# A change to a kernel

A Trainium2 kernel in raw Bass for eight cores. Each change is traced through the code before it is run; then its result is given, and at the end why.

## The inputs

The reference program's inputs, by name, type and shape, before any split over the cores:

~~~text
x: float32 [8, 128, 512]
ctx_4096: float32 [8, 128, 512]
mask_BxSxS2_bk0: bool [8, 128, 128]
L0_attn_q_codes: int32 [512, 4096]
L0_attn_q_scales: float32 [4, 4096]
L0_attn_k_codes: int32 [512, 1024]
L0_attn_k_scales: float32 [4, 1024]
L0_attn_v_codes: int32 [512, 1024]
L0_attn_v_scales: float32 [4, 1024]
L0_attn_o_codes: int32 [4096, 512]
L0_attn_o_scales: float32 [32, 512]
L0_xattn_position_bias: float32 [32, 128, 128]
L0_xattn_ln_weight: float32 [512]
L0_xattn_w_q: float32 [4096, 512]
L0_xattn_w_k: float32 [4096, 512]
L0_xattn_w_v: float32 [4096, 512]
L0_xattn_w_out: float32 [512, 4096]
L0_ffn_gate_w: float32 [8, 512]
L0_ffn_lora_A: float32 [8, 64, 512]
L0_ffn_lora_B: float32 [8, 512, 64]
L1_attn_Wq: float32 [512, 512]
L1_attn_Wk: float32 [512, 128]
L1_attn_Wv: float32 [512, 128]
L1_attn_Wo: float32 [512, 512]
L1_xattn_Wq: float32 [512, 4096]
L1_xattn_bq: float32 [4096]
L1_xattn_Wkv: float32 [512, 2048]
L1_xattn_bkv: float32 [2048]
L1_xattn_Wo: float32 [4096, 512]
L1_xattn_bo: float32 [512]
L1_ffn_weight: float32 [512, 512]
L1_ffn_bias: float32 [512]
L1_ffn_lora_A: float32 [3, 16, 512]
L1_ffn_lora_B: float32 [3, 512, 16]
L1_ffn_lora_start_indices: int32 [4]
~~~

## The kernel

This version passes the check below. Parts that the changes do not touch are left out, as marked.

~~~python
from contextlib import ExitStack
import numpy as np
import concourse.bass as bass
from concourse import mybir
F32 = mybir.dt.float32
F32R = mybir.dt.float32r
I32 = mybir.dt.int32
U8 = mybir.dt.uint8
ALU = mybir.AluOpType
ACT = mybir.ActivationFunctionType
AX = mybir.AxisListType
CORES = 8
S = 128
D = 512
KT = D // 128
NH, HD = 32, 128
G = 4
STEPS = NH // G
NKV = 8
HW1 = D // NH
E, RANK = 8, 64
ADAPTERS, AR = 3, 16
EPS = 1e-5
MASKED = -1e30
HI, LO = 0, 1
TILE = 512
BLOCK = KT * TILE
RAW_SLOTS = 5
SPLIT_SLOTS = 5
NARROW_LAG = 3
BCAST_AHEAD = 3
SELFATT, CROSS0, NARROW, CROSS1 = 0, 1, 2, 3
NORM_OF = {SELFATT: 0, CROSS0: 1, "moe": 2, NARROW: 3, CROSS1: 4, "ffn": 5}
LATE_KV = {0: "k", 1: "v"}
# ... lines 35 to 54 left out
def block_order():
    def steps(layer):
        return [block for s in range(STEPS + 2) for block in step_blocks(layer, s)]
    return ([(SELFATT, "k", 0), (SELFATT, "v", 0)] + steps(SELFATT) + [(CROSS0, "k", 1)] + steps(CROSS0)
            + [("moe", "a", 0), (CROSS1, "k", 1), ("moe", "b", 0), (NARROW, "q", 0), (CROSS1, "v", 0), (NARROW, "o", 0)]
            + steps(CROSS1) + [("ffn", "w", 0)])
ORDER = block_order()
BLOCKS = len(ORDER)
NUMBER = {block: n for n, block in enumerate(ORDER)}
CODE_NUMBER = {}
for _n, _block in enumerate(ORDER):
    if _block[0] == SELFATT:
        CODE_NUMBER[_n] = len(CODE_NUMBER)
CODE_BLOCKS = list(CODE_NUMBER)
CODE_END = max(CODE_NUMBER) + 1
SCALE_ROWS = 64
assert len(CODE_NUMBER) * KT <= 2 * SCALE_ROWS
EARLY_ROWS = [9, 13, 19, 6 * KT]
CODE_ROWS = KT * len(CODE_NUMBER)
def rows_until(n):
    if n + 1 < len(EARLY_ROWS):
        return EARLY_ROWS[n + 1]
    return KT * len([m for m in CODE_NUMBER if m <= n + BCAST_AHEAD])
def pool_tiles(n):
    return 0 if n in CODE_NUMBER else 2
POOL_TILES = [(n, t) for n in range(BLOCKS) for t in range(pool_tiles(n))]
POOL_LOW_BEFORE = [sum(pool_tiles(m) for m in range(n)) for n in range(BLOCKS + 1)]
SPLIT_BEFORE = [sum(m not in CODE_NUMBER for m in range(n)) for n in range(BLOCKS + 1)]
def as_f32(ap):
    return ap.bitcast(F32)
def nothing(*_):
    pass
def product(pe, out, stationary, moving, first, last, each=nothing, between=nothing):
    for kt in range(KT):
        each(HI, kt)
        for part in (HI, LO):
            pe.matmul(out, stationary(HI, kt), moving(part, kt), start=first and kt == 0 and part == HI, stop=False,
                      skip_group_check=True)
    between()
    for kt in range(KT):
        each(LO, kt)
        done = pe.matmul(out, stationary(LO, kt), moving(HI, kt), start=False, stop=last and kt == KT - 1,
                         skip_group_check=True)
    return done
def product_f32(pe, out, stationary, moving, first, last, each=nothing, between=nothing):
    for kt in range(KT):
        each(kt)
        if kt == KT // 2:
            between()
        done = pe.matmul(out, stationary(kt), moving(kt), start=first and kt == 0, stop=last and kt == KT - 1,
                         skip_group_check=True)
    return done
def heads4(ap):
    return ap.rearrange("p (h k) -> p h k", h=G)
def split_end(task):
    n = NUMBER[task]
    end = n + BCAST_AHEAD + 1
    beyond = SPLIT_SLOTS - BCAST_AHEAD
    return min(end + min(max(end + 1 - CODE_END, 0) // 2, beyond), BLOCKS)
class WeightStream:
    def __init__(self, nc, ctx, dram):
        self.dram = dram
        self.raw = ctx.enter_context(nc.sbuf_tensor("weights_raw", [128, RAW_SLOTS, BLOCK], F32))
        self.split = ctx.enter_context(nc.sbuf_tensor("weights_split", [128, SPLIT_SLOTS, 2, BLOCK], F32R))
        self.loaded = [[ctx.enter_context(nc.semaphore(f"block_loaded{i}_{half}")) for half in range(2)]
                       for i in range(RAW_SLOTS)]
        def sem(name):
            return ctx.enter_context(nc.semaphore(name))
        self.dequantized = sem("tile_dequantized")
# ... lines 124 to 127 left out
        self.next = {"load": 0, "high": 0, "pool": 0, "dve": 0}
    def _take(self, who, end):
        first = self.next[who]
        self.next[who] = max(first, end)
        return range(first, end)
    def raw_tiles(self, n, a, z):
        return self.raw[:, n % RAW_SLOTS, a * TILE:z * TILE]
    def split_tiles(self, n, part, a, z):
        return self.split[:, n % SPLIT_SLOTS, part, a * TILE:z * TILE]
    def wait_loaded(self, eng, n, half):
        eng.wait_ge(self.loaded[n % RAW_SLOTS][half], 16 * (n // RAW_SLOTS + 1))
    def load(self, sp, end):
        for n in self._take("load", end):
            layer, kind, i = ORDER[n]
            for half in range(2):
                a, z = KT // 2 * half, KT // 2 * (half + 1)
                old = n - RAW_SLOTS
                if old in CODE_NUMBER:
                    sp.wait_ge(self.used, old + 1)
                elif old >= 0:
                    if pool_tiles(old) > a:
                        sp.wait_ge(self.pool_low, POOL_LOW_BEFORE[old] + min(pool_tiles(old), z))
                    if pool_tiles(old) < z:
                        sp.wait_ge(self.dve_low, SPLIT_BEFORE[old] + 1)
                to = self.raw_tiles(n, a, z)
                if n in CODE_NUMBER:
                    to = to.bitcast(I32)
                sp.dma_start(to, self.dram[layer, kind][i, :, a * TILE:z * TILE]).then_inc(self.loaded[n % RAW_SLOTS][half], 16)
    def high(self, act, end, hold=0):
        half = KT // 2
        for unit in self._take("high", 2 * end - hold):
            n, h = unit // 2, unit % 2
            if n in CODE_NUMBER:
                continue
            if h == 0:
                if n >= SPLIT_SLOTS:
                    act.wait_ge(self.used, n - SPLIT_SLOTS + 1)
            self.wait_loaded(act, n, h)
            act.activation(self.split_tiles(n, HI, half * h, half * (h + 1)),
                           self.raw_tiles(n, half * h, half * (h + 1)), ACT.Copy).then_inc(self.high_done, 1)
    def low_gpsimd(self, pool, end, hold=0):
        for unit in self._take("pool", POOL_LOW_BEFORE[end] - hold):
            n, t = POOL_TILES[unit]
            pool.wait_ge(self.high_done, 2 * SPLIT_BEFORE[n] + 1 + t // 2)
            pool.tensor_tensor(self.split_tiles(n, LO, t, t + 1), self.raw_tiles(n, t, t + 1),
                               as_f32(self.split_tiles(n, HI, t, t + 1)), ALU.subtract).then_inc(self.pool_low, 1)
    def low_vector(self, dve, end):
        for n in self._take("dve", end):
            if n in CODE_NUMBER:
                continue
            a = pool_tiles(n)
            dve.wait_ge(self.high_done, 2 * SPLIT_BEFORE[n] + 2)
            dve.tensor_tensor(self.split_tiles(n, LO, a, KT), self.raw_tiles(n, a, KT),
                              as_f32(self.split_tiles(n, HI, a, KT)), ALU.subtract).then_inc(self.dve_low, 1)
    def wait_ready(self, pe, n):
        pe.wait_ge(self.pool_low, POOL_LOW_BEFORE[n + 1])
        pe.wait_ge(self.dve_low, SPLIT_BEFORE[n + 1])
    def wait_dequantized(self, pe, n, t):
        pe.wait_ge(self.dequantized, KT * CODE_NUMBER[n] + t + 1)
    def tile(self, n, t, part):
        return self.split_tiles(n, part, t, t + 1)
def decoder(nc, a, out):
    with ExitStack() as ctx:
        def sb(name, shape, dt=F32):
            return ctx.enter_context(nc.sbuf_tensor(name, shape, dt))
        def sem(name):
            return ctx.enter_context(nc.semaphore(name))
        stream = WeightStream(nc, ctx, a["blocks"])
# ... lines 196 to 206 left out
        qT, kT_step = sb("qT", [128, G, S]), sb("kT_step", [128, G, S])
# ... lines 208 to 226 left out
        head_mask = sb("head_mask", [128, 3, G, S])
# ... lines 228 to 231 left out
        small_raw = sb("small_raw", [128, KT, 2 * 128 + E + ADAPTERS * AR])
# ... lines 233 to 240 left out
        bias_o, bias_ffn = sb("bias_o", [128, D]), sb("bias_ffn", [128, D])
        (prob, key, rest, share0, share1, shares, rank_first) = (sb(n, [128, E]) for n in (
            "prob", "key", "rest", "share0", "share1", "shares", "rank_first"))
        best0, best1, neg_top, total, inverse, best_key = (sb(n, [128, 1]) for n in (
            "best0", "best1", "neg_top", "total", "inverse", "best_key"))
        hidden = direct
        narrow_k_products = masked_scores[:, 0:128], masked_scores[:, 128:256]
        n_starts = a["starts"].shape[0]
        up_w = sb("up_w", [ADAPTERS * AR, D])
        starts_i, starts_f = sb("starts_i", [128, n_starts], I32), sb("starts_f", [128, n_starts])
        batch_number = sb("batch_number", [128, 1])
        begun, begun_count = sb("begun", [128, n_starts]), sb("begun_count", [128, 1])
        adapter_number, adapter_on = sb("adapter_number", [128, ADAPTERS]), sb("adapter_on", [128, ADAPTERS])
        down, downT = sb("down", [128, ADAPTERS * AR]), probsT[0:ADAPTERS * AR, 0:S]
        banks = {n: ctx.enter_context(nc.psum_tensor(n, [128, TILE], F32)) for n in (
            "y_bank", "proj0_bank", "proj1_bank", "turn0_bank", "turn1_bank", "score_bank", "probsT_bank", "outT_bank")}
        y_bank, proj0, proj1, turn0, turn1, score0, probsT_bank, outT_bank = (b[:] for b in banks.values())
        early_rows = rows_until(NUMBER[SELFATT, "q", 1] - 1)
        def bcast_bank(r):
            free = (proj1, turn1, outT_bank, probsT_bank) if r < early_rows else (proj1, turn1)
            return free[r % len(free)]
        def bcast_before(r):
            same = [old + 1 for old in range(r) if bcast_bank(old) is bcast_bank(r)]
            return same[-1] if same else 0
        norm_banks = (turn0, score0)
        gate = probsT_bank[:, 0:E]
        def slot(layer, s):
            return s % (3 if layer == NARROW else 2)
        TAILS = ((CROSS0, STEPS - 1), (CROSS1, STEPS - 1))
        HALVES = ((0, range(G // 2)), (1, range(G // 2, G)))
        def parts(layer, s):
            return HALVES if (layer, s) in TAILS else ((1, range(G)),)
        def query_parts(layer, s):
            return HALVES if (layer, s) == (CROSS1, 0) else ((1, range(G)),)
        def cols_of(heads):
            return slice(heads.start * S, heads.stop * S)
        def is_second_half(layer, s, part):
            return (layer, s) in TAILS and part == 1
        def probs_slot(layer, s):
            return (probs[:, 0], probs[:, 1], masked_scores[:])[slot(layer, s)]
        def turned_probs(layer, s, part=1):
            if layer == NARROW and s % 2:
                return y_bank, q_tok[:]
            return turn0 if is_second_half(layer, s, part) else probsT_bank, probsT[:]
        def score_bank(layer, s, part=1):
            if layer == NARROW:
                return (score0, turn1, proj0)[slot(layer, s)]
            return turn1 if is_second_half(layer, s, part) else score0
        def query_bank(layer, s, part=1):
            return turn1 if part == 1 and len(query_parts(layer, s)) > 1 else turn0
        def attend_bank(layer, s, part=1):
            return score0 if is_second_half(layer, s, part) else outT_bank
        x_loaded, ident_loaded, context_loaded = sem("x_loaded"), sem("ident_loaded"), sem("context_loaded")
        scales_loaded = [sem(f"scales_loaded{i}") for i in range(2)]
        rope_loaded, tables_loaded, rows_loaded = sem("rope_loaded"), sem("tables_loaded"), sem("rows_loaded")
        small_loaded, causal_loaded, bias_v_loaded = sem("small_loaded"), sem("causal_loaded"), sem("bias_v_loaded")
        head_bias_loaded = [sem(f"head_bias_loaded{i}") for i in range(3)]
        stats_step, centered_ready, norm_turned = sem("norm_step"), sem("centered_ready"), sem("norm_turned")
        half_set = sem("half_set")
        mean_ready, squares_ready = sem("first_mean_ready"), sem("first_squares_ready")
        radicand_ready, factor_ready, rstd_ready = sem("radicand_ready"), sem("factor_ready"), sem("rstd_ready")
        xT_high, xT_ready = sem("xT_high"), sem("xT_ready")
        x_biased = sem("x_biased")
        scales_high, scales_ready, choice_ready = sem("scales_high"), sem("scales_ready"), sem("choice_ready")
        bcast_done = sem("scale_broadcast")
        context_high, context_ready = sem("context_high"), sem("context_ready")
        small_high, small_ready = sem("small_high"), sem("small_ready")
        mask_ready, head_mask_ready = sem("mask_ready"), sem("head_mask_ready")
        causal_ready = sem("causal_ready")
        act_read, dve_read = sem("projection_read_scalar"), sem("projection_read_vector")
        rotated, keys_rotated = sem("rotated"), sem("narrow_keys_rotated")
        q_turned, q_ready = sem("q_turned"), sem("qT_ready")
        k_turned, k_ready = sem("k_turned"), sem("kT_ready")
        scored, biased, maxed, exped = sem("scored"), sem("scores_masked"), sem("row_max"), sem("exped")
        inverted, probs_ready = sem("sum_inverted"), sem("probs_ready")
        probs_turned, probsT_ready, attended = sem("probs_turned"), sem("probsT_ready"), sem("attended")
        outT_high, outT_ready = sem("outT_high"), sem("outT_ready")
        kv1_done, kv1_ready = sem("kv1_done"), sem("kv1_ready")
        gated, gate_exped, gate_step = sem("gated"), sem("gate_exped"), sem("gate_step")
        narrow_out_ready, narrow_out_turned = sem("narrow_out_ready"), sem("narrow_out_turned")
        hidden_ready = sem("hidden_scaled")
        down_done, down_ready, down_turned, downT_ready = (sem(n) for n in (
            "down_done", "down_ready", "down_turned", "downT_ready"))
        adapter_step, numbers_set = sem("adapter_step"), sem("numbers_set")
        y_done, y_stored, out_ready = sem("y_done"), sem("y_stored"), sem("out_ready")
        tasks = [b for b in ORDER if b[1] in "qkv" and b[0] != "moe"]
        def reader(task):
            layer, kind, _ = task
            if layer in (SELFATT, NARROW):
                return "act" if kind == "v" else "dve"
            return "dve" if kind == "v" else "act"
        def bank_of(task):
            layer, kind, i = task
            if layer == NARROW or layer == SELFATT and kind == "q":
                return proj0
            if layer == SELFATT:
                return score0 if (kind, i) == ("v", 0) else y_bank
            if layer == CROSS0:
                return (proj0, proj1)[[t for t in tasks if t[0] == CROSS0].index(task) % 2]
            return proj1 if kind in "kv" and task != (CROSS1, "v", 1) else (proj0, proj1)[i % 2 if kind == "q" else 0]
# ... lines 341 to 344 left out
        def wait_read(eng, task):
            eng.wait_ge(act_read if reader(task) == "act" else dve_read, read_count[task])
        def bank_before(task):
            before = [t for t in tasks[:tasks.index(task)] if t[0] == task[0] and bank_of(t) is bank_of(task)]
            return before[-1] if before else None
        def at(layer, s, part=1):
            return STEPS * layer + s + 1 + sum(tail < (layer, s) for tail in TAILS) + is_second_half(layer, s, part)
        first_of_norm = {(SELFATT, "k", 0), (CROSS0, "q", 0), (NARROW, "q", 0), (CROSS1, "q", 0)}
        def q_turns(layer, s, part=1):
            if layer <= CROSS0:
                return STEPS * layer + s + 1
            return 2 * STEPS + 1 + (s + 1 + part if layer == CROSS1 and s == 0 else s + 2 if layer == CROSS1 else 0)
        def outs(layer, s=0, part=1):
            if layer == "moe":
                return at(CROSS0, STEPS - 1) + 1
            if layer == NARROW:
                return outs("moe") + 1
            return at(layer, s, part) - (STEPS - 2) * (layer == CROSS1)
        def lows(layer, s=0, part=1):
            return outs(layer, s, part) - STEPS
        def at_wide(layer, s, part=1):
            return at(layer, s, part) - STEPS * (layer > NARROW)
        def inversions(layer, s, part=1):
            padded = 0 if layer == SELFATT else at(*((layer, s, part) if layer == CROSS0 else TAILS[0])) - STEPS
            return at_wide(layer, s, part) + padded
        K_TURNS = {}
        for task in tasks:
            if task[1] == "k":
                K_TURNS[task] = len(K_TURNS) + 1
        NARROW_K_TURN = len(K_TURNS) + 1
        ROTATIONS = {}
        for task in [t for t in tasks if t[0] == SELFATT and t[1] in "kq"] + [(NARROW, "q", 0)]:
            ROTATIONS[task] = len(ROTATIONS) + 1
        block = ctx.enter_context(nc.Block())
        tables = [(ln_weight, "ln_weight"), (mask_bytes, "mask"), (cos1, "cos1"), (sin1, "sin1"), (kv_rows, "kv_rows"),
                  (bias_q, "bias_q"), (bias_k, "bias_k"), (up_w, "ffn_up"), (batch_number, "batch_number")]
        rows = [(bias_o, "bias_o"), (bias_ffn, "bias_ffn"), (starts_i, "starts")]
        @block.sync
        def _(sp):
            def load(end):
                stream.load(sp, end)
            sp.dma_start(ident[:], a["ident"]).then_inc(ident_loaded, 16)
            sp.dma_start(scales_raw[:, 0, :], a["scales0"][0]).then_inc(scales_loaded[0], 16)
            sp.dma_start(x[:], a["x"]).then_inc(x_loaded, 16)
            load(2)
            for to, name in ((cos0, "cos0"), (sin0, "sin0")):
                sp.dma_start(to[:], a[name]).then_inc(rope_loaded, 16)
            load(RAW_SLOTS)
            sp.dma_start(causal_raw[:], a["causal"]).then_inc(causal_loaded, 16)
            load(RAW_SLOTS + 2)
            sp.dma_start(scales_raw[:, 1, :], a["scales0"][1]).then_inc(scales_loaded[1], 16)
            load(RAW_SLOTS + 3)
            for to, name in tables:
                sp.dma_start(to[:], a[name]).then_inc(tables_loaded, 16)
            load(2 * RAW_SLOTS + 1)
            for to, name in rows:
                sp.dma_start(to[:], a[name].partition_broadcast(128)).then_inc(rows_loaded, 16)
            sp.dma_start(masked_scores[:], a["contextT"]).then_inc(context_loaded, 16)
            sp.dma_start(small_raw[:], a["small"]).then_inc(small_loaded, 16)
            for s in range(STEPS):
                load(NUMBER[CROSS0, "v", s])
                if s >= 3:
                    sp.wait_ge(biased, s - 3 + 1)
                sp.dma_start(head_mask[:, s % 3], a["position_bias"][s]).then_inc(head_bias_loaded[s % 3], 16)
                if s == 5:
                    sp.wait_ge(small_ready, 1)
                    sp.dma_start(bias_v, a["bias_v"].partition_broadcast(128)).then_inc(bias_v_loaded, 16)
            load(BLOCKS)
            for half in range(2):
                cols = slice(half * D // 2, (half + 1) * D // 2)
                sp.wait_ge(out_ready, half + 1)
                sp.dma_start(out[:, cols], x[:, cols]).then_inc(y_stored, 16)
            sp.wait_ge(y_stored, 32)
        @block.tensor
        def _(pe):
            def broadcast_row(r):
                if r % SCALE_ROWS == 0:
                    pe.wait_ge(choice_ready, 1)
                    pe.wait_ge(scales_ready, r // SCALE_ROWS + 1)
                if bcast_before(r) > 0:
                    pe.wait_ge(stream.dequantized, bcast_before(r))
                row = r % SCALE_ROWS
                pe.matmul(bcast_bank(r), row_choice[:, row:row + 1].broadcast_to([128, 128]),
                          scales[:, r // SCALE_ROWS, :], start=True, stop=True).then_inc(bcast_done, 1)
            def turn(bank, tok, last_inc, heads=range(G)):
                for h in heads:
                    last = pe.transpose(bank[:, h * 128:(h + 1) * 128], tok[:, h * 128:(h + 1) * 128], ident[:])
                last.then_inc(last_inc, 1)
            def broadcast_between(n, kt):
                if n < CODE_END:
                    first, end = rows_until(n - 1), rows_until(n)
                    for r in range(first + (end - first) * kt // 4, first + (end - first) * (kt + 1) // 4):
                        broadcast_row(r)
            def stay_busy(products):
                for _ in range(products):
                    pe.matmul(proj0, identR[:], causal4[:].rearrange("p h k -> p (h k)"), start=True, stop=True)
# ... lines 441 to 453 left out
            def wait_input(number, kt):
                if kt % 2 == 0:
                    pe.wait_ge(xT_high, 2 * number + kt // 2 + 1)
            def wait_input_low(number):
                pe.wait_ge(xT_ready, 2 * number)
            def project(task, between=nothing):
# ... lines 460 to 465 left out
                if layer == SELFATT:
                    def each_code(kt):
                        broadcast_between(n, kt)
                        if fresh:
                            wait_input(NORM_OF[layer], kt)
                        stream.wait_dequantized(pe, n, kt)
                    product_f32(pe, bank_of(task), lambda kt: xT_whole[:, kt, :], lambda kt: stream.raw_tiles(n, kt, kt + 1),
                                True, True, each_code, between).then_inc(used, 1)
                    return
                stream.wait_ready(pe, n)
                if task == (CROSS0, "k", 0):
                    pe.wait_ge(context_ready, 1)
                if task == (CROSS0, "v", 0):
                    pe.wait_ge(stream.dequantized, KT * len(CODE_NUMBER))
                src = contextT if kind in "kv" and layer in (CROSS0, CROSS1) else xT
                def each(part, kt):
                    if part == HI:
                        broadcast_between(n, kt)
                    if fresh and part == HI:
                        wait_input(NORM_OF[layer], kt)
                def before_low():
                    if fresh:
                        wait_input_low(NORM_OF[layer])
                    between()
                product(pe, bank_of(task), lambda p, kt: src[:, p, kt, :], lambda p, kt: stream.tile(n, kt, p),
                        True, True, each, before_low).then_inc(used, 1)
            def output(layer, s, between):
# ... lines 493 to 495 left out
                if layer == SELFATT:
                    def each_code(h):
                        broadcast_between(n, h)
                        if h == 0:
                            pe.wait_ge(outT_high, outs(layer, s))
                        stream.wait_dequantized(pe, n, h)
                    product_f32(pe, y_bank, lambda h: outT_whole[:, h * 128:(h + 1) * 128],
                                lambda h: stream.raw_tiles(n, h, h + 1), s == 0, s == STEPS - 1, each_code, between)\
                        .then_inc(used, 1)
                    return
                stream.wait_ready(pe, n)
                def each(part, h):
                    for half, heads in parts(layer, s):
                        if h == heads.start:
                            pe.wait_ge(*((outT_high, outs(layer, s, half)) if part == HI else (outT_ready, lows(layer, s, half))))
                product(pe, y_bank, lambda p, h: outT[:, p, h * 128:(h + 1) * 128], lambda p, h: stream.tile(n, h, p),
                        s == 0, s == STEPS - 1, each, between).then_inc(used, 1)
            def turn_probs(layer, s):
                for part, heads in parts(layer, s):
                    if layer == NARROW:
                        pe.wait_ge(exped, at(layer, s))
                    else:
                        pe.wait_ge(probs_ready, at_wide(layer, s, part))
                    turn(turned_probs(layer, s, part)[0], probs_slot(layer, s), probs_turned, heads)
# ... lines 520 to 571 left out
            def turn_q(layer, s):
                if layer == SELFATT:
                    pe.wait_ge(rotated, ROTATIONS[layer, "q", s])
                    if s == 0:
                        pe.wait_ge(k_ready, K_TURNS[layer, "k", 0])
                for part, heads in query_parts(layer, s):
                    if layer != SELFATT:
                        pe.wait_ge(act_read, read_count[layer, "q", s] - 1 + part)
                    turn(query_bank(layer, s, part), q_tok, q_turned, heads)
            def turn_k(task):
                layer, _, i = task
                if layer == SELFATT:
                    pe.wait_ge(rotated, ROTATIONS[task])
                else:
                    wait_read(pe, task)
                    if layer == CROSS1 and i > 0:
                        pe.wait_ge(k_ready, K_TURNS[task] - 1)
                turn(turn0 if layer == SELFATT else turn1, k_tok, k_turned)
            def turn_on_the_way(layer, s):
                if s <= STEPS:
                    turn_probs(layer, s - 1)
                if s < STEPS and layer != SELFATT:
                    turn_q(layer, s)
# ... lines 595 to 621 left out
            def whole_block(task, bank, stationary, first, last_of_sum, each=nothing, between=nothing):
                n = NUMBER[task]
                stream.wait_ready(pe, n)
                product(pe, bank, stationary, lambda p, kt: stream.tile(n, kt, p), first, last_of_sum, each, between)\
                    .then_inc(used, 1)
            def small_product(bank, cols, number, finished):
                product(pe, bank, lambda p, kt: xT[:, p, kt, :], lambda p, kt: small_w[:, p, kt, cols], True, True,
                        lambda part, kt: wait_input(number, kt) if part == HI else None,
                        lambda: wait_input_low(number)).then_inc(finished, 1)
# ... lines 631 to 660 left out
            def turn_narrow():
                pe.wait_ge(keys_rotated, 1)
                pe.wait_ge(k_ready, K_TURNS[CROSS1, "k", 1])
                pe.transpose(turn1[:, 0:128], k_tok[:, 0:128], ident[:]).then_inc(k_turned, 1)
                pe.wait_ge(rotated, ROTATIONS[NARROW, "q", 0])
                turn(turn0, q_tok, q_turned)
# ... lines 667 to 686 left out
            def turn_down():
                pe.wait_ge(down_ready, 1)
                pe.transpose(turn0[0:ADAPTERS * AR, 0:S], down[:], ident[:]).then_inc(down_turned, 1)
# ... lines 690 to 693 left out
        def _(act):
            def high(task, hold=0):
                stream.high(act, split_end(task), hold)
            def norm(number):
                for half in range(2):
# ... lines 699 to 708 left out
                    last.then_inc(xT_high, 1)
            def read_projection(task, to, cols=slice(0, TILE)):
                layer, kind, _ = task
                act.wait_ge(used, NUMBER[task] + 1)
                if kind == "q" or layer == SELFATT:
                    act.wait_ge(factor_ready, NORM_OF[layer] + 1)
                    act.activation(to, bank_of(task)[:, cols], ACT.Copy, scale=factor[:]).then_inc(act_read, 1)
                else:
                    act.activation(to, bank_of(task)[:, cols], ACT.Copy).then_inc(act_read, 1)
            def probs_back(layer, s):
                for part, heads in parts(layer, s):
                    act.wait_ge(probs_turned, at(layer, s, part))
                    act.activation(probsT[:, cols_of(heads)], turned_probs(layer, s, part)[0][:, cols_of(heads)], ACT.Copy)\
                       .then_inc(probsT_ready, 1)
            def exps(layer, s):
                for part, heads in parts(layer, s):
                    act.wait_ge(maxed, at(layer, s, part))
                    src = masked_scores[:] if layer == CROSS0 else score_bank(layer, s, part)
                    for h in heads:
                        sums = exp_sums[:, G * s + h:G * s + h + 1] if layer == NARROW else exp_sum[:, s % 2, h:h + 1]
                        last = act.activation(probs_slot(layer, s)[:, h * S:(h + 1) * S], src[:, h * S:(h + 1) * S], ACT.Exp,
                                              bias=neg_max[:, slot(layer, s), h:h + 1], accum_out=sums)
                    last.then_inc(exped, 1)
            def out_high(layer, s):
                for part, heads in parts(layer, s):
                    act.wait_ge(attended, at(layer, s, part))
                    to = outT_whole[:, cols_of(heads)] if layer == SELFATT else outT[:, HI, cols_of(heads)]
                    act.activation(to, attend_bank(layer, s, part)[:, cols_of(heads)], ACT.Copy)\
                       .then_inc(outT_high, 1)
            def keys_back(task):
                i = task[2]
                act.wait_ge(k_turned, K_TURNS[task])
                to = kT_all[:, G * i:G * (i + 1), :]
                if task[0] == CROSS1:
                    for h in range(G):
                        last = act.activation(to[:, h, :], turn1[:, h * S:(h + 1) * S], ACT.Identity,
                                              bias=bias_k[:, G * i + h:G * i + h + 1])
                else:
                    last = act.activation(to.rearrange("p h k -> p (h k)"), turn0, ACT.Copy)
                last.then_inc(k_ready, 1)
            def queries_back(layer, s):
                act.wait_ge(q_turned, q_turns(layer, s))
                act.activation(qT[:].rearrange("p h k -> p (h k)"), turn0, ACT.Copy).then_inc(q_ready, 1)
            def normalize(layer, s):
                act.wait_ge(inverted, inversions(layer, s))
                for h in range(G):
                    head = probs[:, s % 2, h * S:(h + 1) * S]
                    last = act.activation(head, head, ACT.Copy, scale=inv_sum[:, s % 2, h:h + 1])
                last.then_inc(probs_ready, 1)
            def read_task(task):
                layer, kind, i = task
                if kind == "k":
                    read_projection(task, k_tok[:])
                elif kind == "v":
                    read_projection(task, v_all[:, i * D:(i + 1) * D])
                else:
                    for _, heads in query_parts(layer, i):
                        read_projection(task, q_tok[:, cols_of(heads)], cols_of(heads))
            def attention(layer):
                for s in range(STEPS + 2):
# ... lines 769 to 813 left out
                    if layer == SELFATT and s == 6:
                        act.wait_ge(small_loaded, 16)
                        act.activation(small_w[:, HI], small_raw[:], ACT.Copy).then_inc(small_high, 1)
            def scales_high_part(stack):
                act.wait_ge(scales_loaded[stack], 16)
                act.activation(scales[:, stack, :], scales_raw[:, stack, :], ACT.Copy).then_inc(scales_high, 1)
# ... lines 820 to 865 left out
            high((NARROW, "o", 0))
            norm(NORM_OF[CROSS1])
            attention(CROSS1)
            norm(NORM_OF["ffn"])
            act.wait_ge(down_turned, 1)
            act.activation(downT, turn0[0:ADAPTERS * AR, 0:S], ACT.Copy).then_inc(downT_ready, 1)
        @block.vector
        def _(dve):
            steps_done = {stats_step: 0, gate_step: 0, adapter_step: 0}
            def chain(instruction, on):
                steps_done[on] += 1
                instruction.then_inc(on, 1)
                dve.wait_ge(on, steps_done[on])
            def dequantize(rows):
                for r in rows:
                    n, kt = CODE_BLOCKS[r // KT], r % KT
                    if kt % 2 == 0:
                        stream.wait_loaded(dve, n, kt // 2)
                    dve.wait_ge(bcast_done, r + 1)
                    raw = stream.raw_tiles(n, kt, kt + 1)
                    dve.scalar_tensor_tensor(raw, raw.bitcast(I32), 8.0, bcast_bank(r), ALU.subtract, ALU.mult)\
                       .then_inc(stream.dequantized, 1)
            def rows_during(task):
                return range(rows_until(NUMBER[task] - 1), rows_until(NUMBER[task]))
            def low(task, hold=0):
                stream.low_vector(dve, split_end(task) - hold)
            def add_y(last_block):
                dve.wait_ge(used, NUMBER[last_block] + 1)
                chain(dve.scalar_tensor_tensor(x[:], y_bank, 1.0, x[:], ALU.mult, ALU.add, accum_out=row_sum[:]), stats_step)
            def norm(number, between=nothing, before_low=nothing):
                for half in range(2) if number != NORM_OF[SELFATT] else ():
                    cols = slice(half * D // 2, (half + 1) * D // 2)
                    dve.scalar_tensor_tensor(centered[:, cols], row_sum[:].broadcast_to([128, D // 2]), -1.0 / D, x[:, cols],
                                             ALU.mult, ALU.add).then_inc(centered_ready, 1)
                between()
                rms = number == NORM_OF[CROSS0]
                def low_parts():
                    for half in range(2):
                        dve.wait_ge(xT_high, 2 * number + half + 1)
# ... lines 905 to 954 left out
            def rotate_narrow(bank, n, table, to_direct, to_crossed, counted):
                w = HW1
                src = bank.rearrange("p (h o d) -> p h o d", o=2, d=w // 2)
                to = to_crossed.rearrange("p (h o d) -> p h o d", o=2, d=w // 2)
                dve.scalar_tensor_tensor(to_direct.rearrange("p (h d) -> p h d", d=w),
                                         bank.rearrange("p (h d) -> p h d", d=w), factor[:],
                                         cos1[:, table, :].unsqueeze(1).broadcast_to([128, n, w]), ALU.mult, ALU.mult)
                for o in range(2):
                    sine = sin1[:, table, o * w // 2:(o + 1) * w // 2]
                    last = dve.scalar_tensor_tensor(to[:, :, o, :], src[:, :, 1 - o, :], factor[:],
                                                    sine.unsqueeze(1).broadcast_to([128, n, w // 2]), ALU.mult, ALU.mult)
                last.then_inc(counted, 1)
            def out_low(layer, s):
                for part, heads in parts(layer, s):
                    dve.wait_ge(outT_high, outs(layer, s, part))
                    cols = cols_of(heads)
                    dve.tensor_tensor(outT[:, LO, cols], attend_bank(layer, s, part)[:, cols], as_f32(outT[:, HI, cols]),
                                      ALU.subtract).then_inc(outT_ready, 1)
            def turned_low(layer):
                dve.wait_ge(outT_high, outs(layer))
                dve.tensor_tensor(outT[:, LO, :], turn0, as_f32(outT[:, HI, :]), ALU.subtract).then_inc(outT_ready, 1)
            def row_max(layer, s):
                for part, heads in parts(layer, s):
                    dve.wait_ge(scored, at(layer, s, part))
                    some = slice(heads.start, heads.stop)
                    scores = heads4(score_bank(layer, s, part))[:, some]
                    if layer == CROSS0:
                        masked = heads4(masked_scores[:])[:, some]
                        dve.wait_ge(head_mask_ready, s + 1)
                        dve.tensor_tensor(masked, scores, head_mask[:, s % 3, some], ALU.add).then_inc(biased, 1)
                        dve.wait_ge(biased, at(layer, s, part) - STEPS)
                        scores = masked
                    dve.tensor_reduce(neg_max[:, slot(layer, s), some], scores, AX.X, ALU.max, negate=True).then_inc(maxed, 1)
            def invert(layer, s, part=1, heads=range(G)):
                dve.wait_ge(exped, at(layer, s, part))
                inv = inv_sum[:, s % 2, heads.start:heads.stop]
                dve.reciprocal(inv, exp_sum[:, s % 2, heads.start:heads.stop]).then_inc(inverted, 1)
                if layer == CROSS0:
                    dve.wait_ge(inverted, inversions(layer, s, part) - 1)
                    dve.tensor_scalar(inv, inv, row_any[:], None, ALU.mult).then_inc(inverted, 1)
            def normalize(layer, s):
                for part, heads in parts(layer, s):
                    invert(layer, s, part, heads)
                    dve.wait_ge(inverted, inversions(layer, s, part))
                    p = heads4(probs_slot(layer, s))[:, heads.start:heads.stop]
                    inv = inv_sum[:, s % 2, heads.start:heads.stop]
                    dve.tensor_tensor(p, p, inv.unsqueeze(2).broadcast_to([128, len(heads), S]), ALU.mult)\
                       .then_inc(probs_ready, 1)
# ... lines 1003 to 1022 left out
            def keys_of_step(s):
                dve.wait_ge(k_turned, K_TURNS[CROSS0, "k", s])
                dve.tensor_copy(kT_step[:].rearrange("p h k -> p (h k)"), turn1).then_inc(k_ready, 1)
            def cross_attention_step(layer, s):
                if 0 < s < STEPS and layer == CROSS0:
# ... lines 1028 to 1040 left out
                if s < STEPS and layer == CROSS1:
                    for part, heads in query_parts(layer, s):
# ... lines 1043 to 1045 left out
                        dve.scalar_tensor_tensor(qT[:, some], heads4(query_bank(layer, s, part))[:, some], HD ** -0.5,
                                                 bias.unsqueeze(2).broadcast_to([128, len(heads), S]),
                                                 ALU.mult, ALU.add).then_inc(q_ready, 1)
                    low((layer, "q", s))
                if (CROSS1, "v", 1) in step_blocks(layer, s):
# ... lines 1051 to 1067 left out
            def values_of_step(s):
                dve.wait_ge(used, NUMBER[CROSS0, "v", s] + 1)
                dve.tensor_copy(v_step[:, s % 2], bank_of((CROSS0, "v", s))).then_inc(dve_read, 1)
            def choose_adapter():
                dve.wait_ge(rows_loaded, 16 * len(rows))
                chain(dve.tensor_copy(starts_f[:], starts_i[:]), adapter_step)
                chain(dve.tensor_tensor(begun[:], batch_number[:].broadcast_to([128, n_starts]), starts_f[:], ALU.is_ge),
                      adapter_step)
                chain(dve.tensor_reduce(begun_count[:], begun[:], AX.X, ALU.add), adapter_step)
                chain(dve.tensor_tensor(adapter_on[:], begun_count[:].broadcast_to([128, ADAPTERS]), adapter_number[:],
                                        ALU.is_equal), adapter_step)
            def values_back(i):
                dve.wait_ge(used, NUMBER[CROSS1, "v", i] + 1)
                dve.wait_ge(bias_v_loaded, 16)
                dve.tensor_tensor(v_all[:, i * D:(i + 1) * D], bank_of((CROSS1, "v", i)),
                                  bias_v[:, i * D:(i + 1) * D], ALU.add).then_inc(dve_read, 1)
            dve.wait_ge(ident_loaded, 16)
            dve.tensor_tensor(row_choice[:], ident[:, 0:64], ident[:, 64:128], ALU.add).then_inc(choice_ready, 1)
            def scales_low(stack):
                dve.wait_ge(scales_high, stack + 1)
                dve.tensor_tensor(scales[64:128, stack, :], scales_raw[64:128, stack, :],
                                  as_f32(scales[64:128, stack, :]), ALU.subtract).then_inc(scales_ready, 1)
            scales_low(0)
            dve.wait_ge(x_loaded, 16)
# ... lines 1092 to 1097 left out
            for s in range(STEPS + 2):
# ... lines 1099 to 1101 left out
                if s == 4:
                    dve.wait_ge(tables_loaded, 16 * len(tables))
                    dve.tensor_scalar(pad_add[:], mask_bytes[:], 1.0, -MASKED, ALU.subtract, ALU.mult)
                    dve.tensor_reduce(row_any[:], mask_bytes[:], AX.X, ALU.max).then_inc(mask_ready, 1)
# ... lines 1106 to 1127 left out
            for left, best, share in ((prob, best0, share0), (rest, best1, share1)):
                chain(dve.tensor_reduce(best[:], left[:], AX.X, ALU.max), gate_step)
                if left is rest:
                    dve.tensor_scalar(total[:], best0[:], best1[:], std[:], ALU.add, ALU.mult).then_inc(gate_step, 1)
                    steps_done[gate_step] += 1
                chain(dve.scalar_tensor_tensor(key[:], left[:], best[:], rank_first[:], ALU.is_equal, ALU.mult), gate_step)
# ... lines 1134 to 1161 left out
            for half in range(2):
                some = slice(half * G, (half + 1) * G)
                dve.tensor_tensor(kT_heads[:, some], turn1[:, 0:128].unsqueeze(1).broadcast_to([128, G, S]),
                                  kv_rows[:, some].unsqueeze(2).broadcast_to([128, G, S]), ALU.mult).then_inc(kv1_ready, 1)
            for s in range(STEPS + NARROW_LAG - 1):
                if s < STEPS:
# ... lines 1168 to 1183 left out
            dve.tensor_tensor(hidden[:].rearrange("p (h d) -> p h d", d=HW1), outT_bank.rearrange("p (h d) -> p h d", d=HW1),
                              inv_sums[:].unsqueeze(2).broadcast_to([128, NH, HW1]), ALU.mult).then_inc(narrow_out_ready, 1)
            turned_low(NARROW)
            add_y((NARROW, "o", 0))
# ... lines 1188 to 1206 left out
        def _(pool):
            def low(task, hold=0):
                stream.low_gpsimd(pool, split_end(task), hold)
            def add_rotated(task, to):
                pool.wait_ge(dve_read, read_count[task])
                pool.tensor_tensor(to[:], direct[:], crossed[:], ALU.add).then_inc(rotated, 1)
            def mask_heads(s):
                pool.wait_ge(head_bias_loaded[s % 3], 16 * (s // 3 + 1))
                pool.tensor_tensor(head_mask[:, s % 3], head_mask[:, s % 3],
                                   pad_add[:].unsqueeze(1).broadcast_to([128, G, S]), ALU.add)\
                    .then_inc(head_mask_ready, 1)
            def norm(number):
                if number == NORM_OF[SELFATT]:
                    pool.wait_ge(squares_ready, 1)
                    pool.tensor_scalar(var_eps[:], sum_squares[:], 1.0 / D, EPS, ALU.mult, ALU.add).then_inc(radicand_ready, 1)
                pool.wait_ge(radicand_ready, number + 1)
                rms = number == NORM_OF[CROSS0]
                if rms:
                    pool.tensor_tensor(factor[:], radicand[:], minus_half[:], ALU.pow).then_inc(factor_ready, 1)
                pool.tensor_tensor(rstd[:] if rms else factor[:], var_eps[:], minus_half[:], ALU.pow)\
                    .then_inc(rstd_ready if rms else factor_ready, 1)
            def add_bias(number, bias):
                pool.wait_ge(radicand_ready, number + 1)
                pool.tensor_tensor(x[:], x[:], bias[:], ALU.add).then_inc(x_biased, 1)
# ... lines 1231 to 1271 left out
            norm(NORM_OF[CROSS1])
            pool.wait_ge(rows_loaded, 16 * len(rows))
            add_bias(NORM_OF[CROSS1], bias_o)
            low((NARROW, "o", 0))
# ... lines 1276 to 1280 left out
def tables():
    f = np.float32
    def signed(sin):
        return np.concatenate([-sin, sin], axis=1)
# ... lines 1285 to 1287 left out
    cos0, sin0 = np.tile(np.cos(angle), (1, 2)), signed(np.sin(angle))
# ... lines 1289 to 1296 left out
    cos1, sin1 = np.tile(np.cos(phase), (1, 2)), signed(np.sin(phase))
    def query_and_key(table, width):
        return np.stack([table * f(width ** -0.5), table], axis=1).astype(f)
# ... lines 1300 to 1303 left out
def columns(w):
    n = w.shape[1] // TILE
    return np.ascontiguousarray(w.reshape(KT, 128, n, TILE).transpose(2, 1, 0, 3).reshape(n, 128, BLOCK))
def rows(w):
    n = w.shape[0] // TILE
    return np.ascontiguousarray(w.reshape(n, KT, 128, TILE).transpose(0, 2, 1, 3).reshape(n, 128, BLOCK))
def layout(t):
    c = np.ascontiguousarray
    def rotary(w):
        return w.reshape(w.shape[0], -1, HD // 2, 2).transpose(0, 1, 3, 2).reshape(w.shape[0], -1)
# ... lines 1314 to 1336 left out
    def whole(w):
        return w.reshape(KT, 128, -1).transpose(1, 0, 2)
# ... lines 1339 to 1350 left out
def batch_layout(t, b):
    c = np.ascontiguousarray
    return {"x": c(t["x"][b]),
            "contextT": c(t["ctx_4096"][b].T.reshape(KT, 128, S).transpose(1, 0, 2).reshape(128, KT * S)),
            "mask": c(t["mask_BxSxS2_bk0"][b]), "batch_number": np.full((128, 1), b, np.float32)}
def build_program(block_shapes, shapes):
    nc = bass.Bass("TRN2", target_bir_lowering=False)
    handles = {name: nc.dram_tensor(f"in_{name}", shape, dt, kind="ExternalInput").ap() for name, (shape, dt) in shapes.items()}
    handles["blocks"] = {key: nc.dram_tensor(f"weights_{key[0]}_{key[1]}", shape, dt, kind="ExternalInput").ap()
                         for key, (shape, dt) in block_shapes.items()}
    out = nc.dram_tensor("out_x", (S, D), F32, kind="ExternalOutput").ap()
    decoder(nc, handles, out)
    return nc
def named(arrays):
    return {f"in_{name}": v for name, v in arrays.items()}
def kernel(**inputs):
    from concourse.bass_utils import run_bass_kernel_spmd
    t = {name: np.asarray(v) for name, v in inputs.items()}
    blocks, shared = layout(t)
    own = [batch_layout(t, b) for b in range(CORES)]
    nc = build_program({k: (v.shape, mybir.dt.from_np(v.dtype)) for k, v in blocks.items()},
                       {k: (v.shape, mybir.dt.from_np(v.dtype)) for k, v in (shared | own[0]).items()})
    weights = {f"weights_{layer}_{kind}": v for (layer, kind), v in blocks.items()}
    r = run_bass_kernel_spmd(nc, [weights | named(shared | own[b]) for b in range(CORES)], core_ids=list(range(CORES)))
    return np.stack([r.results[b]["out_x"] for b in range(CORES)])
~~~

## The check

Each version is built for the chip and then run in the instruction-level simulator with its race detector on. The run must end, and the outputs must be finite and agree with the reference within bounds. A version can fail by a data race, a semaphore race, a deadlock, NaN or inf, wrong values, a read of memory that it has not written, or a refusal by the build. The simulator fills memory that was never written with NaN and refuses most reads of bytes that still belong to an earlier tile. The race detector takes semaphore waits and drains, with what follows from them, as order. Queue order serves between TensorE's matmuls and transposes, except in the row-tile case below; on another engine it does not order a compute instruction's write after an earlier compute instruction's read, whatever the distance. It also counts as data races, when nothing orders them, two engines on one PSUM bank and 32-partition quadrant, reads included; two matmuls from different row tiles of one tiling mode into one bank and quadrant; and two Pool instructions in which different Q7 cores both read or both write the same 16 partitions, the cores being counted from each operand's start partition. A wait on an engine's compute instruction covers its earlier compute instructions. Most reads of SBUF or PSUM bytes last written under another tensor's name are refused, padding included.

## Change 1, to the kernel above

~~~diff
--- before.py
+++ after.py
@@ -70,7 +70,8 @@
 SCALE_ROWS = 64
 assert len(CODE_NUMBER) * KT <= 2 * SCALE_ROWS
 EARLY_ROWS = [9, 13, 19, 6 * KT]
-CODE_ROWS = KT * len(CODE_NUMBER)
+SPREAD_BY_DMA = [r for r in range(EARLY_ROWS[-1], KT * len(CODE_NUMBER)) if r % 2]
+SPREAD_BY_PE = [r for r in range(KT * len(CODE_NUMBER)) if r not in SPREAD_BY_DMA]
 def rows_until(n):
     if n + 1 < len(EARLY_ROWS):
         return EARLY_ROWS[n + 1]
@@ -258,10 +259,12 @@
         early_rows = rows_until(NUMBER[SELFATT, "q", 1] - 1)
         def bcast_bank(r):
             free = (proj1, turn1, outT_bank, probsT_bank) if r < early_rows else (proj1, turn1)
-            return free[r % len(free)]
+            return free[SPREAD_BY_PE.index(r) % len(free)]
         def bcast_before(r):
-            same = [old + 1 for old in range(r) if bcast_bank(old) is bcast_bank(r)]
+            same = [old + 1 for old in SPREAD_BY_PE if old < r and bcast_bank(old) is bcast_bank(r)]
             return same[-1] if same else 0
+        spread_rows = [kT_step[:].rearrange("p h k -> p (h k)"), head_mask[:, 2].rearrange("p h k -> p (h k)"),
+                       *(small_raw[:].rearrange("p k c -> p (k c)")[:, i * TILE:(i + 1) * TILE] for i in range(2))]
         norm_banks = (turn0, score0)
         gate = probsT_bank[:, 0:E]
         def slot(layer, s):
@@ -303,6 +306,7 @@
         x_biased = sem("x_biased")
         scales_high, scales_ready, choice_ready = sem("scales_high"), sem("scales_ready"), sem("choice_ready")
         bcast_done = sem("scale_broadcast")
+        spread_loaded = [sem(f"scale_row_loaded{i}") for i in range(len(spread_rows))]
         context_high, context_ready = sem("context_high"), sem("context_ready")
         small_high, small_ready = sem("small_high"), sem("small_ready")
         mask_ready, head_mask_ready = sem("mask_ready"), sem("head_mask_ready")
@@ -382,7 +386,15 @@
         @block.sync
         def _(sp):
             def load(end):
-                stream.load(sp, end)
+                for n in range(stream.next["load"], end):
+                    for i, r in enumerate(SPREAD_BY_DMA):
+                        if CODE_BLOCKS[r // KT] == n:
+                            if i >= len(spread_rows):
+                                sp.wait_ge(stream.dequantized, SPREAD_BY_DMA[i - len(spread_rows)] + 1)
+                            row = a["scales0"][r // SCALE_ROWS, r % SCALE_ROWS]
+                            sp.dma_start(spread_rows[i % len(spread_rows)], row.partition_broadcast(128))\
+                              .then_inc(spread_loaded[i % len(spread_rows)], 16)
+                    stream.load(sp, n + 1)
             sp.dma_start(ident[:], a["ident"]).then_inc(ident_loaded, 16)
             sp.dma_start(scales_raw[:, 0, :], a["scales0"][0]).then_inc(scales_loaded[0], 16)
             sp.dma_start(x[:], a["x"]).then_inc(x_loaded, 16)
@@ -418,6 +430,8 @@
         @block.tensor
         def _(pe):
             def broadcast_row(r):
+                if r in SPREAD_BY_DMA:
+                    return
                 if r % SCALE_ROWS == 0:
                     pe.wait_ge(choice_ready, 1)
                     pe.wait_ge(scales_ready, r // SCALE_ROWS + 1)
@@ -881,9 +895,15 @@
                     n, kt = CODE_BLOCKS[r // KT], r % KT
                     if kt % 2 == 0:
                         stream.wait_loaded(dve, n, kt // 2)
-                    dve.wait_ge(bcast_done, r + 1)
+                    if r in SPREAD_BY_DMA:
+                        i = SPREAD_BY_DMA.index(r)
+                        dve.wait_ge(spread_loaded[i % len(spread_rows)], 16 * (i // len(spread_rows) + 1))
+                        row = spread_rows[i % len(spread_rows)]
+                    else:
+                        dve.wait_ge(bcast_done, SPREAD_BY_PE.index(r) + 1)
+                        row = bcast_bank(r)
                     raw = stream.raw_tiles(n, kt, kt + 1)
-                    dve.scalar_tensor_tensor(raw, raw.bitcast(I32), 8.0, bcast_bank(r), ALU.subtract, ALU.mult)\
+                    dve.scalar_tensor_tensor(raw, raw.bitcast(I32), 8.0, row, ALU.subtract, ALU.mult)\
                        .then_inc(stream.dequantized, 1)
             def rows_during(task):
                 return range(rows_until(NUMBER[task] - 1), rows_until(NUMBER[task]))
~~~

### Trace

1. The diff, hunk by hunk.
 - Module level: `CODE_ROWS` goes. `SPREAD_BY_DMA` is the odd rows from `EARLY_ROWS[-1]` = 24, and `SPREAD_BY_PE` is the rest.
 - `bcast_bank` and `bcast_before` index by position in `SPREAD_BY_PE` (proj1, turn1, outT_bank, probsT_bank).
 - `spread_rows`: four [128, 512] F32 places: `kT_step`, `head_mask[:, 2]`, and two pieces of `small_raw`.
 - `spread_loaded`: four new semaphores.
 - SP `load(end)`: row DMAs before each block's load.
 - PE `broadcast_row`: returns for DMA rows.
 - DVE `dequantize`: picks the semaphore and the operand per row.

2. Row numbers. Four query heads groups of `STEPS` = 8 give 8 "q" and 8 "o" blocks. `(SELFATT, "k", 0)` and `(SELFATT, "v", 0)` bring the count to at least 18. `step_blocks` is left out. If keys and values have a second block each (NKV = 8 heads, G = 4 per block), there are 20 code blocks and 80 rows, within the assert of 128. DMA rows are then 25, 27, ..., 79, with i = (r - 25) / 2. Code block b >= 6 has i = 2(b - 6) and the next: b = 6 uses places 0 and 1, b = 7 places 2 and 3, b = 8 places 0 and 1, b = 9 places 2 and 3. Odd b always uses the two `small_raw` pieces.

3. Is the row that the DMA brings the value PE used to broadcast? `row_choice` sums ident columns 0:64 and 64:128, so PE adds partition row and partition row + 64 of the scales. `scales_high_part` rounds all rows and `scales_low` makes rows 64:128 the remainder. The sum is the raw row up to rounding, if `layout` repeats the 64 rows. `layout` is left out, but the high and low scheme requires that. `a["scales0"][r // 64, r % 64]` is then the right vector of 512.

4. PE banks. Could a skipped row lose the wait at `r % SCALE_ROWS == 0`? Rows 0 and 64 are even and stay on PE, so both `scales_ready` waits remain. Row 24 has index 24, row 26 index 25, row 28 index 26, row 78 index 51. `bcast_before(r)` takes the last PE row in the same bank and waits for its `dequantized` count old + 1, and DVE counts all rows in order. Each bank is therefore read before it is rewritten. `bcast_done` counts PE rows only, and DVE waits for `SPREAD_BY_PE.index(r) + 1`: for row 26 that is 26, matching 26 PE rows. This closes.

5. The operand on DVE. `scalar_tensor_tensor` has raw and row both in SBUF from partition 0, so the same start quadrant, and both are [128, 512]. The rearranged `kT_step` and `head_mask[:, 2]` are contiguous; `small_raw` has 4 * (256 + 8 + 48) = 1248 floats per partition, and the pieces end at 1024. Legal and in bounds.

6. The semaphores. On place j, DMA i + 4 is issued after `wait_ge(dequantized, SPREAD_BY_DMA[i] + 1)`, and DVE passed `spread_loaded` for i before that dequantization. Thus two increments of 16 are never in flight together on one semaphore. No semaphore race there.

7. Can SP's new wait block for ever? Taking contiguous numbers, block 8 waits for rows 25 and 27, counts 26 and 28. Those belong to block 6, whose tiles were loaded earlier, and are dequantized during task 3 (`rows_until(3)` covers blocks up to 6). SP already waits for `used` >= 4 to load block 8. Block 10 waits for counts 34 and 36, block 8's rows, dequantized during task 5, beside the existing `used` >= 6. The tables are issued before block 8. The order is met, with no cycle in the printed lines.

8. `head_mask[:, 2]` and `kT_step`. Their later owners are `position_bias[2]` and `keys_of_step`. The SP loop issues `position_bias[2]` only after loading blocks up to `(CROSS0, "v", 2)`, and each of those loads waits for `used` five blocks back, which reaches past the code blocks and so past their dequantization if at least five blocks lie between, as the cross steps' "q", "k", "v" and "o" kinds suggest. `kT_step` is rewritten behind `k_turned`. Left-out lines hold any other self-attention use. No fault is shown here.

9. `small_raw`. Its real owner is `sp.dma_start(small_raw[:], a["small"]).then_inc(small_loaded, 16)`, issued straight after `load(2 * RAW_SLOTS + 1)` = load(11), the tables of rows and contextT. None of these lines waits. Question: have the borrowed pieces been finished with by then? Within load(11), block 9 issues i = 6 and 7 (rows 37 and 39) into the two pieces. Block 10 then waits only for counts 34 and 36 and for `used` >= 6. Nothing on SP waits for `spread_loaded[2]`, `spread_loaded[3]` or for `dequantized` >= 38 or 40. The small DMA writes the same bytes that row 37's DMA writes and that DVE reads for row 37. The Trainium skill's DMA page says two DMAs are not ordered by queue and that only the completion semaphore gives order. These are two unordered writes and an unordered write against a read.

10. Does a later line close it from the other side? `load` continues in the CROSS0 loop: `load(NUMBER[CROSS0, "v", 0])` covers code blocks 11 onward. Block 11 (rows 45 and 47) waits for counts 38 and 40, then overwrites the pieces of `small_raw`. It waits for neither `small_loaded` nor `small_high`. Blocks 13, 15, 17 and so on do the same. ACT reads all of `small_raw` at SELFATT step 6; its wait there for `small_loaded` >= 16 does not order the spread DMAs, so some of them may write before, during or after that read. Even if ACT read after a spread, the router, key and value weights in `small_w` would hold scale rows.

11. Does this depend on `step_blocks`? load(11) covers at most 11 blocks, and there are at least 18 code blocks, so some odd-indexed code block of 11 or above is always issued after the small DMA. The conflict with `small_raw` stays whatever the exact order.

12. Weighing. The banks, the row values, the operands and the new semaphores close. The fault is the reuse of `small_raw`, whose own load sits in the middle of the spread rows. The missing order holds on every schedule, and the detector meets it at the small DMA, before the wrong `small_w` could reach an output. Wrong values would follow behind it. The forecast is a data race in SBUF.

Verdict before the run: it fails with a data race (chance of passing: 3 in 100).

### Result

The version failed with a data race.

~~~text
RaceCondition: Single-core race (core 0)
WRITE(small_raw) without proper synchronization with prior op WRITE(small_raw) that updates scale_row_loaded2 to 32, but this WRITE only waited on scale_row_loaded2 >= 16. Both are SDMA packets (numbered per (queue, engine) ring, over the whole run, in the order their producers registered them): prior is packets on HWDGE queue of SP (qSPDynamicHW) engines 0,1,2,3,4,5,6,7,8,9,10,11,12,13,14,15 (#40 on engine 0); current is packets on HWDGE queue of SP (qSPDynamicHW) engines 0,1,2,3,4,5,6,7,8,9,10,11,12,13,14,15 (#52 on engine 0): same ring (engine 0), but no packet from #40 up to (not including [cut]
Prior Instruction I-97 :  SP DMACopy out=[dt.float32@small_raw_set:[[1248, 128], [1, 512]]] in=[dt.float32@in_scales0_set+18944:[[0, 128], [1, 512]]] queue=qSPDynamicHW mode=Copy oob_is_err=True cce_op=AluOpType.bypass single_packet=False ant_dge_precooked=True  update:S[scale_row_loaded2]+=16
Current Instruction I-116 :  SP DMACopy out=[dt.float32@small_raw_set:[[1248, 128], [1, 1248]]] in=[dt.float32@in_small_set:[[1248, 128], [1, 1248]]] queue=qSPDynamicHW mode=Copy oob_is_err=True cce_op=AluOpType.bypass single_packet=False ant_dge_precooked=True  update:S[small_loaded]+=16
~~~

## Trying a fix

Step 9 found this: I-97 reads offset 18944 = 37 * 512, row 37, raising `scale_row_loaded2` to 32; I-116 is the `small` load, ordered only after 16. Steps 10 and 11 require `small_raw` to leave `spread_rows` entirely; two places remain, without new memory.

~~~diff
--- before.py
+++ after.py
@@ -264,6 +264,5 @@
             same = [old + 1 for old in SPREAD_BY_PE if old < r and bcast_bank(old) is bcast_bank(r)]
             return same[-1] if same else 0
-        spread_rows = [kT_step[:].rearrange("p h k -> p (h k)"), head_mask[:, 2].rearrange("p h k -> p (h k)"),
-                       *(small_raw[:].rearrange("p k c -> p (k c)")[:, i * TILE:(i + 1) * TILE] for i in range(2))]
+        spread_rows = [kT_step[:].rearrange("p h k -> p (h k)"), head_mask[:, 2].rearrange("p h k -> p (h k)")]
         norm_banks = (turn0, score0)
         gate = probsT_bank[:, 0:E]
~~~

No spread DMA touches `small_raw` now. Counts and waits follow `len(spread_rows)`. Block b's row DMAs wait for block b - 1's rows, dequantized around task b - 4, which needs no block b, so no cycle is visible. Rows 77 and 79 now use `kT_step` and `head_mask[:, 2]`; the last output's wait for `dequantized`, then `used` or `k_turned`, should order later owners. Left-out uses of either tensor are the main risk. Chance of passing: 82 in 100.

The patched version passed the check.

The pass confirms that `kT_step` and `head_mask[:, 2]` suffice; the patched version was not run on a chip. The patch cures the fault: `small_raw` leaves `spread_rows`. It gives up two of four places, so from block 7 on each spread block's row DMAs wait for the block before. The try's "require `small_raw` to leave `spread_rows` entirely" is too strong: the pieces could be borrowed only for rows before the `small` load, with a wait for their last use there. Waits on both sides of that load are less certain: block 11's row DMAs would then wait for `small_ready`, which comes only after ACT's read at self-attention step 6, and whether that can end rests on left-out lines. `step_blocks` and any left-out use of the two tensors stayed unseen, so the order against their later owners rests on the pass, not on printed lines.

## Why change 1 failed

The rule is in the message and in the Trainium skill's DMA page: one queue does not order two DMAs' writes, and a wait for the first one's completion does. Before the change, the printed lines give `small_raw` one writer. A chip would likely be harmed too (not run): the writes may land in either order, and block 11 and later odd code blocks overwrite `small_raw` without waiting for ACT's read into `small_w`.

The trace in hindsight. The forecast was right, and step 9 decided it. Step 8 is false in "each of those loads waits for `used` five blocks back": `load` waits for `used` only if `old in CODE_NUMBER`, otherwise for `pool_low` or `dve_low`. Its conclusion also rested on the left-out `step_blocks`; the patched version still borrows both tensors of that step, now up to rows 77 and 79, and passed. Step 10's "would hold scale rows" is said of such a DMA landing before ACT's read, which the step itself had left open. That second fault is absent from the patched version. Steps 2 and 3 leaned on left-out block counts and `layout`.

To carry over. When a change borrows a buffer as staging space, find the buffer's own load, whichever queue issues it, and check that it is ordered by semaphore waits after the last borrowed write and read, and that any borrowed write after it is ordered after its real reader.
